# A change to a kernel

A Trainium2 kernel in raw Bass. Each change is traced through the code before it is run; then its result is given, and at the end why.

## The inputs

The reference program's inputs, by name, type and shape:

~~~text
x: float32 [4, 2048, 512]
ctx_1024: float32 [4, 154, 512]
g_xattn: float32 [1]
g_ffn: float32 [1]
L0_xattn_Wq: float32 [512, 512]
L0_xattn_Wk: float32 [512, 512]
L0_xattn_Wv: float32 [512, 512]
L0_xattn_Wo: float32 [512, 512]
L0_ffn_W_r: float32 [512, 512]
L0_ffn_W_k: float32 [512, 512]
L0_ffn_W_v: float32 [512, 512]
L0_ffn_mu_r: float32 [512]
L0_ffn_mu_k: float32 [512]
~~~

## The kernel

This version passes the check below. Parts that the changes do not touch are left out, as marked.

~~~python
from contextlib import ExitStack
import concourse.bass as bass
from concourse import mybir
F32 = mybir.dt.float32
F32R = mybir.dt.float32r
F16 = mybir.dt.float16
ALU = mybir.AluOpType
ACT = mybir.ActivationFunctionType
AX = mybir.AxisListType
HI, LO = 0, 1
PRODUCTS = ((HI, HI), (HI, LO), (LO, HI))
def flamingo_block(nc, x, ctx_columns, g_xattn, g_ffn, Wq, Wk, Wv, Wo, W_r, W_k, W_v, mu_r, mu_k, out):
    B, T, D = x.shape
    H = 16
    DH = D // H
    P = 128
    C = D // P
    G = H // 4
    N = 512
# ... lines 20 to 22 left out
    S = 154
    TAIL = 32
    OVER = P + TAIL - S
    SCALE = float(DH) ** -0.5
    EPS = 1e-5
    assert D == C * P == 512 and DH == 32 and C == G == TT and P < S <= P + TAIL and T % N == 0 and B == 4
    x_tiles = x.rearrange("b (n t p) d -> (b n) t p d", t=TT, p=P)
    x_strips = x.rearrange("b (n a t s) d -> (b n) a s t d", a=4, t=TT, s=TAIL)
    out_tiles = out.rearrange("b (n t p) d -> (b n) t p d", t=TT, p=P)
    k_scratch = nc.dram_tensor("k_scratch", [B, P, 2, G, P], F32, kind="Internal").ap()
    kt_scratch = nc.dram_tensor("kt_scratch", [P, 2, G, B * TAIL], F32, kind="Internal").ap()
    v_scratch = nc.dram_tensor("v_scratch", [B, P, 2, D], F16, kind="Internal").ap()
    xt_scratch = nc.dram_tensor("xt_scratch", [2, P, N // TAIL, 2 * TAIL], F32, kind="Internal").ap()
    vt_scratch = nc.dram_tensor("vt_scratch", [B, TAIL, 2, D], F16, kind="Internal").ap()
    with ExitStack() as ctx:
# ... lines 38 to 41 left out
        def sem(name):
            return ctx.enter_context(nc.semaphore(name))
        def as_loaded(name):
            with nc.sbuf_tensor(f"{name}_loaded", [P, 2, C, N], F32) as whole:
                return whole[:, LO, :, :]
# ... lines 47 to 50 left out
        with nc.sbuf_tensor("p_even", [P, 4, 2, N], F16) as p_even:
# ... lines 52 to 63 left out
        k_tail = sb("k_tail", [P, 2, G, 4, TAIL], F32R)
        v_main = sb("v_main", [P, 2, D], F16)
        v_tail = sb("v_tail", [P, 2, G, 4, TAIL], F16)
        ones_main = sb("ones_main", [P, DH], F16)
        ones_tail = sb("ones_tail", [P, 4, DH], F16)
        xa = sb("xa", [P, TT, D], F32)
        x1 = sb("x1", [P, TT, D], F32)
        pq = sb("pq", [P, 5, 2, N], F16)
        p_even_tail = sb("p_even_tail", [P, 2, N], F16)
        place = sb("place", [P, 8, N], F32)
# ... lines 74 to 81 left out
        carry = sb("carry", [P, C], F32)
        mu = sb("mu", [P, 2, C], F32)
        gate = sb("gate", [P, 4], F32)
        gate_tanh = sb("gate_tanh", [P, 2], F32)
        stats = sb("stats", [P, 2, TT, 6], F32)
        stats_last = sb("stats_last", [P, 2, 6], F32)
        mv = sb("mv", [P, 2, TT, 2], F32)
        ve = sb("ve", [P, 2, TT], F32)
        rstd = sb("rstd", [P, 2, TT], F32)
        nm = sb("nm", [P, 2, TT], F32)
        nb = sb("nb", [P, 2, TT], F32)
        eps = sb("eps", [P, 1], F32)
        recip = sb("recip", [P, N // 32], F32)
        def p_place(ffn, g, n):
# ... lines 96 to 101 stand in the diff
        attn32 = place[:, 5, :]
        diff = place[:, 4:8, :]
        xn2 = (xa[:, 0, :], xa[:, 1, :])
        xn1 = (place[:, 6, :], place[:, 7, :])
        turned = [xa[:, 2 * h:2 * h + 2, :].rearrange("p t n -> p (t n)").rearrange("p (k t s) -> p k t s", t=2, s=TAIL) for h in range(2)]
        xnT_part = [xnT[:, n, :, :].rearrange("p c (a h n) -> p c a h n", a=4, h=2) for n in range(2)]
        xnT_loaded_part = xnT_loaded.rearrange("p c (a h n) -> p c a h n", a=4, h=2)
        q32 = (xa[:, 2, :], xa[:, 3, :], xa[:, 2, :], xa[:, 3, :])
        xk_end, xr_end = xnT, buf4
        k2_end = [place[:, c % 2, N // 2 * (c // 2):N // 2 * (c // 2 + 1)] for c in range(C)]
        th_end = [buf3_loaded[:, t, :] for t in range(TT)]
        s_bank = [psum(f"s_bank{n}") for n in range(4)]
        o_bank, d_bank = psum("o_bank"), psum("d_bank")
        g_bank = [psum(f"g_bank{n}") for n in range(2)]
# ... lines 116 to 132 left out
        k_loaded, v_loaded = sem("k_loaded"), sem("v_loaded")
# ... lines 134 to 137 left out
        out_stored = [sem(f"out_stored{t}") for t in range(TT)]
        bn_ready, mean_ready, var_eps_ready, rstd_ready, norm_ready = (
            [sem(f"{n}{which}") for which in (1, 2)]
            for n in ("bn_ready", "mean_ready", "var_eps_ready", "rstd_ready", "norm_ready"))
        dve_small = sem("dve_small")
        xn1_ready = sem("xn1_ready")
        xn2_ready = sem("xn2_ready")
        xT_done, xT_hi, xT_lo = sem("xT_done"), sem("xT_hi"), sem("xT_lo")
        xT_turned, xT_stored = sem("xT_turned"), sem("xT_stored")
        xT_lo_pool = sem("xT_lo_pool")
        xT_loaded = [sem(f"xT_loaded{h}") for h in range(2)]
        q_done, q_hi, q_copied, q_lo = sem("q_done"), sem("q_hi"), sem("q_copied"), sem("q_lo")
        max_done = sem("max_done")
        reduced = sem("reduced")
        mT_done, mT_ready = sem("mT_done"), sem("mT_ready")
        scores_done = sem("scores_done")
        p_hi, p_full, p_lo = sem("p_hi"), sem("p_full"), sem("p_lo")
        av_done = sem("av_done")
        d_turned, recip_ready, recip_spread, attn32_ready = (
            sem(n) for n in ("d_turned", "recip_ready", "recip_spread", "attn32_ready"))
        attn_hi, attn_lo = sem("attn_hi"), sem("attn_lo")
        wo_done, x1_ready = sem("wo_done"), sem("x1_ready")
        x2_done, x2_ready = sem("x2_done"), sem("x2_ready")
        x2_first, carry_ready = sem("x2_first"), sem("carry_ready")
        diff_ready = sem("diff_ready")
        xn2_last, x2_half = sem("xn2_last"), sem("x2_half")
        wo_half, x1_half, bn_half, mean_last, aggregated, var_last = (
            sem(n) for n in ("wo_half", "x1_half", "bn_half", "mean_last", "aggregated", "var_last"))
        diff_last = [sem("diff_last01"), sem("diff_last23")]
        xk_mixed, xk_hi = sem("xk_mixed"), sem("xk_hi")
        xr_mixed, xr_hi = sem("xr_mixed"), sem("xr_hi")
        xk_lo, xr_lo = sem("xk_lo"), sem("xr_lo")
        k_done, k2_ready, k2_hi, k2_lo = (sem(n) for n in ("k_done", "k2_ready", "k2_hi", "k2_lo"))
# ... lines 171 to 174 left out
        score_bank = [s_bank[n % 4] for _ in range(G) for n in range(5)]
        ROUNDS = [[(g, t) for t in range(3)] for g in range(3)] + [[(g, 3) for g in range(3)], [(3, t) for t in range(3)], [(3, 3)]]
        MAX_UNITS = 4 * len(ROUNDS)
        LAST = BLOCKS - 1
        xT_bank = [d_bank, s_bank[1], s_bank[2], s_bank[3]]
        x2_bank = [(o_bank, d_bank)[t % 2] for t in range(TT)]
        mT_bank = o_bank
        xk_bank = [(o_bank, d_bank)[c % 2] for c in range(C)]
        xr_bank = [d_bank, d_bank, o_bank, d_bank]
        K_BANK = R_BANK = V_BANK = WO_BANK = [g_bank[n] for n in (0, 1, 0, 1)]
        HALF = N // 2
        K_END = s_bank[0:2] + s_bank[3:4] + g_bank[0:1]
        R_END = [g_bank[1], d_bank, g_bank[1], d_bank]
        V_END = [s_bank[2], o_bank, s_bank[0], s_bank[1]]
        V3_END = s_bank[2]
        MIX_END = [s_bank[2], o_bank]
# ... lines 191 to 197 stand in the diff
        gate_of = {len(early): gate[:, 2:3], len(early) + 2: gate[:, 3:4]}
        EARLY_UNITS, ALL_UNITS = C * len(early), C * len(weights)
        def units(n):
            return range(C * n, C * n + C)
        ctx_loaded_at, ctx_parts = (buf3_loaded, xnT_loaded), (buf3, xnT)
        TILES, FIRST_TILE = (2, 3), (0, 2)
        KV = [(0, "k", g) for g in range(G)] + [(0, "v", m) for m in range(2)] + [
            (1, "k", 0), (1, "k", 1), (1, "v", 0), (1, "k", 2), (1, "v", 1), (1, "k", 3), (1, "v", 2)]
        KV_UNITS, FIRST_LATER = len(KV), G + 2
        LATER_STORES = [16 * (B - 1) if kind == "k" else 16 for _, kind, _ in KV[G + 2:]]
        kv_bank = s_bank[0:3] + s_bank[0:1] + [o_bank, d_bank] + [g_bank[n % 2] for n in range(7)]
        k_stage = place[:, 0:3, :].rearrange("p a n -> p (a n)").bitcast(F32R).rearrange("p (h s n) -> p h s n", h=2, s=2)
        first_keys = x1[:, :, :].bitcast(F32R).rearrange("p a n -> p (a n)").rearrange("p (s g n) -> p s g n", s=2, g=G)
        def v_stage(m):
            return place[:, (4, 7, 6)[m], :].bitcast(F16).rearrange("p (s n) -> p s n", s=2)
        def kv_place(u, part):
            item, kind, n = KV[u]
            if kind == "v":
                return v_stage(n)[:, part, :]
# ... lines 217 to 224 left out
        def half(h):
            return slice(HALF * h, HALF * h + HALF)
# ... lines 227 to 234 left out
        def _(sp):
            def load_weight(u, signal):
                sp.dma_start(w_loaded(u), weights[u // C][0][P * (u % C):P * (u % C) + P, :]).then_inc(signal, 16)
            def load_ctx(item):
                first, last = P * FIRST_TILE[item], P * (FIRST_TILE[item] + TILES[item])
                sp.dma_start(ctx_loaded_at[item][:, :, 0:last - first],
                             ctx_columns[:, first:last].rearrange("(c p) n -> p c n", p=P)).then_inc(ctx_loaded[item], 16)
            def load_first_keys():
                sp.wait_ge(kv_hi, G)
                sp.wait_ge(kv_lo, G)
                made = first_keys.bitcast(F32)
                sp.dma_start(k_all[:, :, 0:P].bitcast(F32), made[:, HI, :, P:2 * P]).then_inc(k_loaded, 16)
                sp.dma_start(k_low[:, :, :].bitcast(F32), made[:, LO, :, P:2 * P]).then_inc(k_loaded, 16)
            def store_first_keys():
                sp.dma_start(kt_scratch, first_keys[:, :, :, 0:P].bitcast(F32)).then_inc(k_stored, 16)
                sp.dma_start(k_scratch[0], first_keys[:, :, :, P:2 * P].bitcast(F32)).then_inc(k_stored, 16)
            def load_first_values():
                sp.wait_ge(kv_hi, G + 2)
# ... lines 253 to 259 stand in the diff
                sp.dma_start(v_scratch[0], v_stage(1)).then_inc(v_stored, 16)
            def store_later(n):
                u = FIRST_LATER + n
                _, kind, m = KV[u]
                sp.wait_ge(kv_hi, u + 1)
                sp.wait_ge(kv_lo, u + 1)
                if kind == "k":
                    for b in range(1, B):
                        sp.dma_start(k_scratch[b, :, :, m, :], k_stage[:, m % 2, :, P * (b - 1):P * b].bitcast(F32)).then_inc(later_stored[n], 16)
                else:
                    sp.dma_start(v_scratch[m + 1], v_stage(m)).then_inc(later_stored[n], 16)
            def load_xa(i, t):
                sp.dma_start(xa[:, t, :], x_tiles[i, t]).then_inc(xa_loaded[t], 16)
            def load_strips(i):
                for a in range(4):
                    rows = slice(DH * a, DH * a + DH)
                    sp.dma_start(xa[rows, :, :], x_strips[i, a]).then_inc(xa_loaded[a], 16)
            def store_turned(i, h):
                sp.wait_ge(xT_turned, i * TT - 2 + 2 * h)
                sp.dma_start(xt_scratch[h], xa[:, 2 * h:2 * h + 2, :].rearrange("p t n -> p (t n)").rearrange("p (k n) -> p k n", n=2 * TAIL)).then_inc(xT_stored, 16)
            def load_turned(i, h):
                sp.wait_ge(xT_stored, i * 32 - 16 + 16 * h)
                squares = xt_scratch[h].rearrange("(a r) (c b) n -> b r c a n", a=4, b=4)
                for b in range(4):
                    rows = slice(DH * b, DH * b + DH)
                    sp.dma_start(xnT_loaded_part[rows, :, :, h, :], squares[b]).then_inc(xT_loaded[h], 16)
            def load_x1(i, t):
                sp.dma_start(x1[:, t, :], x_tiles[i, t]).then_inc(x1_loaded[t], 16)
            def load_keys(i):
                later(sp, scores_done, i * SCORE_UNITS)
                b = i // PER_BATCH
                sp.dma_start(k_all[:, :, 0:P].bitcast(F32), k_scratch[b, :, HI, :, :]).then_inc(k_loaded, 16)
                sp.dma_start(k_all[:, :, P:S].bitcast(F32), kt_scratch[:, HI, :, bass.ds(b * TAIL + OVER, S - P)]).then_inc(k_loaded, 16)
                sp.dma_start(k_low[:, :, :].bitcast(F32), k_scratch[b, :, LO, :, :]).then_inc(k_loaded, 16)
                for j in range(4):
                    rows = slice(DH * j, DH * j + DH)
                    sp.dma_start(k_tail[rows, :, :, j, :].bitcast(F32), kt_scratch[rows, :, :, bass.ds(b * TAIL, TAIL)]).then_inc(k_loaded, 16)
            def load_values(i):
                later(sp, av_done, i * G)
# ... lines 299 to 305 stand in the diff
                sp.dma_start(out_tiles[i, t], x1[:, t, :] if t < TT - 1 else kept).then_inc(out_stored[t], 16)
            def keep_x1(i):
                later(sp, out_stored[TT - 1], 16 * i)
                sp.wait_ge(xn2_last, i + 1)
                sp.dma_start(kept, x1[:, TT - 1, :]).then_inc(x1_kept, 16)
            load_ctx(0)
            for u in range(C):
                load_weight(u, early_loaded[u])
            for t in range(TT):
                load_xa(0, t)
            for u in range(C, 2 * C):
                load_weight(u, early_loaded[u])
            for col, g in enumerate((g_xattn, g_ffn)):
                sp.dma_start(gate[:, col:col + 1], g.rearrange("(a n) -> a n", a=1).to_broadcast([P, 1])).then_inc(small_loaded, 16)
            for n, m in enumerate((mu_r, mu_k)):
# ... lines 321 to 332 left out
            def step(i, ffn, pre):
# ... lines 334 to 356 left out
                else:
# ... lines 358 to 360 left out
                    sp.wait_ge(k_loaded, 16 * (K_LOADS - FIRST_TAILS))
                    sp.wait_ge(first_tails, FIRST_TAILS)
# ... lines 363 to 388 left out
                sp.wait_ge(out_stored[t], 16 * BLOCKS)
        @block.gpsimd
        def _(pool):
            done = [0]
            def link(ins):
                done[0] += 1
                ins.then_inc(chain["pool"], 1)
                pool.wait_ge(chain["pool"], done[0])
            link(nc.gpsimd.memset(ident[:, :], 0.0))
            link(nc.gpsimd.affine_select(out=ident[:, :], in_=ident[:, :], compare_op=ALU.not_equal, fill=1.0,
                                         base=0, pattern=[[-1, P]], channel_multiplier=1))
            nc.gpsimd.memset(flag[:, :], 1.0).then_inc(ident_ready, 1)
            heads = place[:, 6, :].rearrange("p (g j s) -> p g j s", g=G, j=4)
            link(nc.gpsimd.memset(place[:, 6, :], 0.0))
# ... lines 403 to 414 stand in the diff
            nc.gpsimd.affine_select(out=tail_rows[:, :], in_=tail_rows[:, :], compare_op=ALU.is_ge, fill=0.0,
                                    base=DH - 1, pattern=[[DH, B]], channel_multiplier=-1).then_inc(tails_ready, 1)
            pool.wait_ge(heads_ready, 1)
            link(nc.gpsimd.memset(eps[:, :], EPS))
            pool.wait_ge(ident_ready, 1)
            link(nc.gpsimd.memset(flag[:, 0:BLOCKS:PER_BATCH], 0.0))
            link(nc.gpsimd.memset(carry[:, :], 0.0))
            link(nc.gpsimd.memset(mm[:, :], 0.0))
            link(nc.gpsimd.memset(k_tail[:].bitcast(F32), 0.0))
            nc.gpsimd.memset(v_tail[:, :, :, :, :], 0.0).then_inc(consts_ready, 1)
            def norm(which, i, t):
                n = i * TT + t + 1
                last = which == 1 and t == TT - 1
                summed = n if which == 0 else i * (TT - 1) + t + 1
                if last:
                    pool.wait_ge(var_last, i + 1)
                else:
                    pool.wait_ge(mean_ready[which], 2 * summed)
                    nc.gpsimd.tensor_tensor(ve[:, which, t:t + 1], mv[:, which, t, 1:2], eps[:, :], ALU.add).then_inc(var_eps_ready[which], 1)
                    pool.wait_ge(var_eps_ready[which], summed)
                nc.gpsimd.tensor_tensor(rstd[:, which, t:t + 1], ve[:, which, t:t + 1], minus_half[:, :], ALU.pow).then_inc(rstd_ready[which], 1)
                if last:
# ... lines 437 to 443 left out
            def difference(i, t):
# ... lines 445 to 448 left out
                tokens, before = slice(1 + P * t, 1 + P * t + P), slice(P * t, P * t + P)
                nc.gpsimd.tensor_tensor(diff[:, :, before], x2[:, :, tokens], x2[:, :, before], ALU.subtract).then_inc(diff_ready, 1)
            def xT_low_half(i, h, part):
                chunks, n = slice(2 * part, 2 * part + 2), i * TT + 2 * h + part + 1
                pool.wait_ge(xT_hi, n)
                nc.gpsimd.tensor_tensor(xnT_part[LO][:, chunks, :, h, :], xnT_loaded_part[:, chunks, :, h, :],
                                        xnT_part[HI][:, chunks, :, h, :].bitcast(F32), ALU.subtract).then_inc(xT_lo_pool, 1)
            def difference_last(i):
                pool.wait_ge(x2_ready, (i + 1) * TT)
                pool.wait_ge(xk_mixed, i * C + 2)
                nc.gpsimd.tensor_tensor(diff[:, 2:4, N - P:N], x2[:, 2:4, N - P + 1:N + 1], x2[:, 2:4, N - P:N],
                                        ALU.subtract).then_inc(diff_last[1], 1)
            def q_low(i, g):
                pool.wait_ge(q_copied, i * G + g + 1)
                nc.gpsimd.tensor_tensor(buf4[:, LO, g, :], q32[g], buf4[:, HI, g, :].bitcast(F32), ALU.subtract).then_inc(q_lo, 1)
# ... lines 464 to 466 left out
            def k2_low(i, c):
                pool.wait_ge(k2_hi, i * C + c + 1)
                nc.gpsimd.tensor_tensor(buf1[:, LO, c, :], k2[c % 2], buf1[:, HI, c, :].bitcast(F32), ALU.subtract).then_inc(k2_lo, 1)
            def attn_low(i, g):
                pool.wait_ge(attn_hi, i * G + g + 1)
                nc.gpsimd.tensor_tensor(buf3[:, LO, g, :], attn32, buf3[:, HI, g, :].bitcast(F32), ALU.subtract).then_inc(attn_lo, 1)
            def output(i, t):
# ... lines 474 to 476 left out
                rows = x1[:, t, :] if t < TT - 1 else kept
                nc.gpsimd.tensor_tensor(rows, th[t % 2], rows, ALU.add).then_inc(out_ready, 1)
# ... lines 479 to 482 left out
            def ctx_low_later():
                for m in range(TILES[1]):
                    parts, tokens = ctx_parts[1], slice(P * m, P * m + P)
                    pool.wait_ge(ctx_hi, FIRST_TILE[1] + m + 1)
                    nc.gpsimd.tensor_tensor(parts[:, LO, :, tokens], ctx_loaded_at[1][:, :, tokens], parts[:, HI, :, tokens].bitcast(F32),
                                            ALU.subtract).then_inc(ctx_lo_pool, 1)
            def weight_low(some):
                for u in some:
                    pool.wait_ge(w_hi, u + 1)
                    nc.gpsimd.tensor_tensor(w_part(u, LO), w_loaded(u), w_part(u, HI).bitcast(F32), ALU.subtract).then_inc(w_lo_pool, 1)
# ... lines 493 to 499 left out
            for j in range(4):
                rows = slice(DH * j, DH * j + DH)
                nc.gpsimd.tensor_copy(k_tail[rows, :, :, j, :], made[rows, :, :, 0:TAIL]).then_inc(first_tails, 1)
                pool.wait_ge(first_tails, j + 1)
            nc.gpsimd.tensor_copy(k_all[:, :, P:S], made[:, HI, :, OVER:TAIL]).then_inc(first_tails, 1)
            pool.wait_ge(first_tails, FIRST_TAILS)
# ... lines 506 to 566 left out
            for h in range(2):
                for c in range(C):
# ... lines 569 to 572 left out
                    nc.gpsimd.tensor_tensor(buf1[:, LO, c, half(h)], k2_end[c], buf1[:, HI, c, half(h)].bitcast(F32),
                                            ALU.subtract).then_inc(k2_lo, 1)
            for t in range(TT - 1):
                pool.wait_ge(u_ready, LAST * TT + t + 2)
                nc.gpsimd.tensor_tensor(x1[:, t, :], th_end[t], x1[:, t, :], ALU.add).then_inc(out_ready, 1)
        @block.scalar
        def _(act):
            def high(dst, src, done):
                nc.scalar.activation(dst, src, ACT.Copy).then_inc(done, 1)
            def weight_high(u):
# ... lines 583 to 587 left out
                if u // C in gate_of:
                    act.wait_ge(dve_small, 3)
                    nc.scalar.activation(w_part(u, HI), src, ACT.Copy, scale=gate_of[u // C]).then_inc(w_hi, 1)
                else:
                    high(w_part(u, HI), src, w_hi)
            def ctx_high(item):
                act.wait_ge(ctx_loaded[item], 16)
                for m in range(TILES[item]):
                    tokens = slice(P * m, P * m + P)
                    high(ctx_parts[item][:, HI, :, tokens], ctx_loaded_at[item][:, :, tokens], ctx_hi)
            def kv_high(u):
# ... lines 599 to 602 left out
                elif (item, kind, n) == (1, "v", 0):
                    act.wait_ge(v_stored, 32)
                    act.wait_ge(v_loaded, 16 * V_LOADS)
                if (item, kind, n) == (0, "v", 0):
                    act.wait_ge(mask_ready, 1)
                    nc.scalar.activation(kv_place(u, HI), kv_product(u), ACT.Copy, scale=mask[:, :]).then_inc(kv_hi, 1)
# ... lines 609 to 613 left out
            def norm1(i, t):
                act.wait_ge(norm_ready[0], i * TT + t + 1)
                nc.scalar.activation(xa[:, t, :], xa[:, t, :], ACT.Identity, bias=nb[:, 0, t:t + 1],
                                     scale=rstd[:, 0, t:t + 1]).then_inc(xn1_ready, 1)
# ... lines 618 to 621 left out
            def norm1_turn(i, t):
# ... lines 623 to 625 left out
                nc.scalar.activation(xn1[t % 2], xa[:, t, :], ACT.Identity, bias=nb[:, 0, t:t + 1],
                                     scale=rstd[:, 0, t:t + 1]).then_inc(xn1_ready, 1)
            def xT_high_half(i, h, part):
                act.wait_ge(xT_loaded[h], (i - 1) * 64)
                act.wait_ge(av_done, i * G - 1)
                chunks = slice(2 * part, 2 * part + 2)
                high(xnT_part[HI][:, chunks, :, h, :], xnT_loaded_part[:, chunks, :, h, :], xT_hi)
            def norm2(i, t, turned):
# ... lines 634 to 638 left out
                nc.scalar.activation(xn2[t % 2], x1[:, t, :], ACT.Identity, bias=nb[:, 1, t:t + 1],
                                     scale=rstd[:, 1, t:t + 1]).then_inc(xn2_ready, 1)
# ... lines 641 to 654 left out
                nc.scalar.activation(q32[g], Q_BANK[g][:, :], ACT.Copy).then_inc(q_copied, 1)
            def q_split(i, g, loop, turned=False):
                q_high(i, g, loop)
                q_copy(i, g, turned)
            def k2_high(i, c):
                act.wait_ge(k2_ready, i * C + c + 1)
                high(buf1[:, HI, c, :], k2[c % 2], k2_hi)
            def k_relu(i, c):
                act.wait_ge(k_done, i * C + c + 1)
                later(act, k2_lo, i * C)
                nc.scalar.activation(k2[c], K_BANK[c][:, :], ACT.Relu).then_inc(relu_ready[0], 1)
            def exps(i, g, n, ffn):
                m = 5 * g + n
# ... lines 668 to 674 stand in the diff
                if t >= 2:
                    act.wait_ge(out_ready, i * TT + t - 1)
                else:
                    act.wait_ge(k2_lo, i * C + 1)
                    act.wait_ge(xr_mixed, i * C + 1)
                nc.scalar.activation(th[t % 2], bank[t][:, :], ACT.Tanh, scale=0.5).then_inc(th_ready, 1)
            def attn_high(i, g):
                act.wait_ge(attn32_ready, i * G + g + 1)
                high(buf3[:, HI, g, :], attn32, attn_hi)
            def x2_copy(i, t):
                act.wait_ge(x2_done, i * TT + t + 1)
                later(act, r_done, i * TT)
                dst, src = x2[:, :, 1 + P * t:1 + P * t + P], x2_bank[t][:, :].rearrange("p (c n) -> p c n", c=C)
# ... lines 688 to 820 left out
            def end_tanh(t):
                act.wait_ge(r_done, LAST * TT + t + 1)
                nc.scalar.activation(th_end[t], R_END[t][:, :], ACT.Tanh, scale=0.5).then_inc(th_ready, 1)
# ... lines 824 to 857 left out
        def _(dve):
            def low(dst, src, hi, done):
                nc.vector.tensor_tensor(dst, src, hi.bitcast(F32), ALU.subtract).then_inc(done, 1)
            dve.wait_ge(heads_ready, 1)
            nc.vector.tensor_copy(negsel[:, :, :].rearrange("p g n -> p (g n)"), place[:, 6, :]).then_inc(dve_small, 1)
            def weight_low(units):
                for u in units:
                    dve.wait_ge(w_hi, u + 1)
                    if u // C in gate_of:
                        nc.vector.scalar_tensor_tensor(w_part(u, LO), w_loaded(u), gate_of[u // C], w_part(u, HI).bitcast(F32),
                                                       ALU.mult, ALU.subtract).then_inc(w_lo, 1)
                    else:
                        low(w_part(u, LO), w_loaded(u), w_part(u, HI), w_lo)
            def ctx_low():
                for m in range(TILES[0]):
                    parts, tokens = ctx_parts[0], slice(P * m, P * m + P)
                    dve.wait_ge(ctx_hi, m + 1)
                    low(parts[:, LO, :, tokens], ctx_loaded_at[0][:, :, tokens], parts[:, HI, :, tokens], ctx_lo)
            def kv_low_part(u):
                dve.wait_ge(kv_hi, u + 1)
                if KV[u] == (0, "v", 0):
                    nc.vector.scalar_tensor_tensor(kv_place(u, LO), kv_product(u), mask[:, :], kv_place(u, HI),
                                                   ALU.mult, ALU.subtract).then_inc(kv_lo, 1)
                elif KV[u][1] == "v":
                    nc.vector.tensor_tensor(kv_place(u, LO), kv_product(u), kv_place(u, HI), ALU.subtract).then_inc(kv_lo, 1)
                else:
                    low(kv_place(u, LO), kv_product(u), kv_place(u, HI), kv_lo)
            def moments(which, i, t, src):
                nc.vector.bn_stats(stats[:, which, t, :], src).then_inc(bn_ready[which], 1)
                dve.wait_ge(bn_ready[which], i * TT + t + 1)
                nc.vector.tensor_scalar(nm[:, which, t:t + 1], stats[:, which, t, 1:2], stats[:, which, t, 4:5], -0.5,
                                        ALU.add, ALU.mult).then_inc(mean_ready[which], 1)
# ... lines 890 to 911 left out
            def xT_low(i, t):
                dve.wait_ge(xT_hi, i * TT + t + 1)
                cols = slice(P * t, P * t + P)
                src = xT_bank[t][:, :].rearrange("p (c n) -> p c n", c=C)
                nc.vector.tensor_tensor(xnT[:, LO, :, cols], src, xnT[:, HI, :, cols].bitcast(F32), ALU.subtract).then_inc(xT_lo, 1)
            def turn(i, t):
                h = t // 2
                dve.wait_ge(xn1_ready, i * TT + 2 * h + 2)
                nc.vector.transpose(turned[h][:, :, t % 2, :], xn1[t % 2].rearrange("p (k s) -> p k s", s=TAIL)).then_inc(xT_turned, 1)
            def xT_low_part(i):
                dve.wait_ge(xT_hi, i * TT + 3)
                nc.vector.tensor_tensor(xnT_part[LO][:, 0:2, :, 1, :], xnT_loaded_part[:, 0:2, :, 1, :],
                                        xnT_part[HI][:, 0:2, :, 1, :].bitcast(F32), ALU.subtract).then_inc(xT_lo, 1)
            def reduce_max(i, r, heads=range(4)):
                (g, t), pairs = ROUNDS[r][0], len(ROUNDS[r])
                for j in heads:
                    if r == j == 0:
                        later(dve, mT_done, i)
                    dve.wait_ge(max_done, i * MAX_UNITS + 4 * r + j + 1)
                    scores = s_bank[j][:, 0:S * pairs].rearrange("p (n s) -> p n s", n=pairs)
                    column, stride = TAIL * j + 4 * t + g, 4 if ROUNDS[r][-1][1] > t else 1
                    maxima = mm[:, column:column + stride * (pairs - 1) + 1:stride]
                    nc.vector.reduce_max(maxima, scores, AX.X).then_inc(reduced, 1)
# ... lines 935 to 941 stand in the diff
                if g:
                    dve.wait_ge(attn_lo, i * G + g)
                else:
                    later(dve, xr_mixed, i * C)
                nc.vector.transpose(attn32, d_bank[:, :]).then_inc(d_turned, 1)
                dve.wait_ge(d_turned, n)
                nc.vector.reciprocal(recip[:, :], attn32.rearrange("p (q r) -> p q r", r=32)[:, :, 0]).then_inc(recip_ready, 1)
                dve.wait_ge(recip_ready, n)
                nc.vector.transpose(attn32, recip[:, :, None].to_broadcast([P, N // 32, 32])).then_inc(recip_spread, 1)
                dve.wait_ge(recip_spread, n)
                nc.vector.tensor_tensor(attn32, o_bank[:, :], attn32, ALU.mult).then_inc(attn32_ready, 1)
            def k_relu(i, c, bank=K_BANK):
                dve.wait_ge(k_done, i * C + c + 1)
                dve.wait_ge(k2_lo, i * C + c - 1)
                nc.vector.tensor_scalar(k2[c % 2], bank[c][:, :], 0.0, None, ALU.max).then_inc(relu_ready[1], 1)
            def gated(i, t, bank):
                dve.wait_ge(th_ready, i * TT + t + 1)
                dve.wait_ge(v_done, i * TT + t + 1)
                nc.vector.scalar_tensor_tensor(th[t % 2], th[t % 2], 1.0, bank[:, :], ALU.add, ALU.mult).then_inc(u_ready, 1)
            def residual(i, t, whole=True):
                dve.wait_ge(x1_loaded[t], 16 * (i + 1))
                dve.wait_ge(wo_done, i * TT + t + 1)
                nc.vector.tensor_tensor(x1[:, t, :], WO_BANK[t][:, :], x1[:, t, :], ALU.add).then_inc(x1_ready, 1)
# ... lines 965 to 969 left out
            def aggregate_last(i, values, first, second):
                nc.vector.tensor_scalar(nm[:, 1, TT - 1:TT], first, second, -0.5, ALU.add, ALU.mult).then_inc(mean_last, 1)
                nc.vector.bn_aggr(mv[:, 1, TT - 1, :], values).then_inc(aggregated, 1)
                dve.wait_ge(aggregated, i + 1)
                nc.vector.tensor_scalar(ve[:, 1, TT - 1:TT], mv[:, 1, TT - 1, 1:2], EPS, None, ALU.add).then_inc(var_last, 1)
            def residual_last(i):
                t = TT - 1
                dve.wait_ge(x1_loaded[t], 16 * (i + 1))
                for h in range(2):
# ... lines 979 to 982 left out
                    nc.vector.tensor_tensor(x1[:, t, half(h)], WO_LAST[h][:, half(h)], x1[:, t, half(h)],
                                            ALU.add).then_inc((x1_half, x1_ready)[h], 1)
# ... lines 985 to 992 left out
            def norm2_last(i):
# ... lines 994 to 996 left out
                nc.vector.tensor_scalar(xn2[t % 2], x1[:, t, :], mv[:, 1, t, 0:1], rstd[:, 1, t:t + 1],
                                        ALU.subtract, ALU.mult).then_inc(xn2_last, 1)
            def difference_last(i):
                dve.wait_ge(x2_half, i + 1)
                nc.vector.tensor_tensor(diff[:, 0:2, N - P:N], x2[:, 0:2, N - P + 1:N + 1], x2[:, 0:2, N - P:N],
                                        ALU.subtract).then_inc(diff_last[0], 1)
# ... lines 1003 to 1006 left out
            def mix_k(i, c):
# ... lines 1008 to 1015 left out
                nc.vector.scalar_tensor_tensor(xk_bank[c][:, :], diff[:, c, :], mu[:, 1, c:c + 1], x2[:, c, 0:N], ALU.mult, ALU.add).then_inc(xk_mixed, 1)
            def mix_r(i, c, queries=True):
# ... lines 1018 to 1023 left out
                nc.vector.scalar_tensor_tensor(xr_bank[c][:, :], diff[:, c, :], mu[:, 0, c:c + 1], x2[:, c, 0:N], ALU.mult, ALU.add).then_inc(xr_mixed, 1)
            def mix_low(i, dst, c, src, hi_ready, lo_ready):
                dve.wait_ge(hi_ready, i * C + c + 1)
                low(dst[:, LO, c, :], src[c][:, :], dst[:, HI, c, :], lo_ready)
# ... lines 1028 to 1143 left out
            def end_difference(part):
                dve.wait_ge(x2_ready, LAST * TT + 2)
                chunks = slice(2 * part, 2 * part + 2)
                nc.vector.tensor_tensor(diff[:, chunks, P:2 * P], x2[:, chunks, P + 1:2 * P + 1], x2[:, chunks, P:2 * P],
                                        ALU.subtract).then_inc(diff_last[part], 1)
            def end_mix(h, c, m, column, mixed_ready):
# ... lines 1150 to 1155 left out
                nc.vector.scalar_tensor_tensor(MIX_END[c % 2][:, half(h)], diff[:, c, half(h)], mu[:, column, c:c + 1],
                                               x2[:, c, half(h)], ALU.mult, ALU.add).then_inc(mixed_ready, 1)
# ... lines 1158 to 1161 left out
            def end_low(dst, h, c, hi_ready, lo_ready):
                dve.wait_ge(hi_ready, halves(h) + c + 1)
                low(dst[:, LO, c, half(h)], MIX_END[c % 2][:, half(h)], dst[:, HI, c, half(h)], lo_ready)
# ... lines 1165 to 1168 left out
            def end_gated(t):
                dve.wait_ge(th_ready, LAST * TT + t + 1)
                dve.wait_ge(v_done, LAST * TT + t + 1)
                nc.vector.scalar_tensor_tensor(th_end[t], th_end[t], 1.0, V_END[t][:, :], ALU.add, ALU.mult).then_inc(u_ready, 1)
# ... lines 1173 to 1209 left out
            nc.vector.tensor_tensor(kept, th_end[TT - 1], kept, ALU.add).then_inc(out_last, 1)
        @block.tensor
        def _(pe):
            def product(dst, stationary, moving, chunks, before=None):
                for c in range(chunks):
                    if before:
                        before(c)
                    for n, (s, m) in enumerate(PRODUCTS):
                        ins = nc.tensor.matmul(dst, stationary(s, c), moving(m, c), start=(c, n) == (0, 0),
                                               stop=(c, n) == (chunks - 1, len(PRODUCTS) - 1))
                return ins
            def transposed(dst, tiles):
                for n, tile in enumerate(tiles):
                    ins = nc.tensor.transpose(dst[:, P * n:P * n + P], tile, ident[:, :])
                return ins
            def cols(n):
                return slice(P * n, P * n + P)
            def rows(j):
                return slice(DH * j, DH * j + DH)
# ... lines 1229 to 1249 left out
            def xT(i, t):
# ... lines 1251 to 1253 left out
                elif i:
                    pe.wait_ge(p_lo, SCORE_UNITS - 4 + t)
                transposed(xT_bank[t], [xa[:, t, cols(c)] for c in range(C)]).then_inc(xT_done, 1)
            def maxima(i, r, first=False):
                if r == 0:
                    pe.wait_ge(k_loaded, 16 * K_LOADS * (i + 1) - 16 * FIRST_TAILS)
                    if isinstance(i, int) and i == 0:
                        pe.wait_ge(first_tails, FIRST_TAILS)
                    later(pe, p_lo, i * SCORE_UNITS)
                else:
                    pe.wait_ge(reduced, i * MAX_UNITS + 4 * r)
                if not first and r == 4:
                    pe.wait_ge(x1_half, i)
                pe.wait_ge(q_hi, i * G + ROUNDS[r][-1][0] + 1)
                for n, (g, t) in enumerate(ROUNDS[r]):
                    for j in range(4):
                        ins = nc.tensor.matmul(s_bank[j][:, S * n:S * n + S], buf4[rows(j), HI, g, cols(t)], k_all[rows(j), g, :],
                                               start=True, stop=True)
                        if n == len(ROUNDS[r]) - 1:
                            ins.then_inc(max_done, 1)
# ... lines 1274 to 1280 left out
            def query_half(i, g, h):
                for n, (s, m) in enumerate(((HI, HI), (LO, HI), (HI, LO))):
                    if m == LO and g == 0:
# ... lines 1284 to 1286 left out
                    elif m == LO and h:
                        maxima(i + 1, 0)
                    for c in range(C):
                        ins = nc.tensor.matmul(tokens_of(Q_BANK[g][:, :], h), WqT[:, s, c, cols(g)], tokens_of(xnT[:, m, c, :], h), start=(n, c) == (0, 0),
                                               stop=(n, c) == (len(PRODUCTS) - 1, C - 1))
                if h:
                    ins.then_inc(q_done, 1)
# ... lines 1294 to 1297 left out
            def head_scores(i, g):
                if g:
                    pe.wait_ge(p_lo, i * SCORE_UNITS + 5 * g)
                pe.wait_ge(q_lo, i * G + g + 1)
                for k, (s, q) in enumerate(PRODUCTS):
                    for j in range(4):
                        keys = k_all[rows(j), g, 0:P] if s == HI else k_low[rows(j), g, :]
                        nc.tensor.matmul(s_bank[j][:, :], keys, buf4[rows(j), q, g, :], start=k == 0, stop=False)
                if g == 0:
                    pe.wait_ge(mT_ready, i + 1)
                for j in range(4):
                    nc.tensor.matmul(s_bank[j][:, :], negsel[rows(j), g, DH * j:DH * j + 1].to_broadcast([DH, P]), mT[rows(j), :],
                                     start=False, stop=True).then_inc(scores_done, 1)
            def tail_scores(i, g):
                pe.wait_ge(p_lo, i * SCORE_UNITS + 5 * g + 1)
                for k, (s, q) in enumerate(PRODUCTS):
                    nc.tensor.matmul(s_bank[0][:, :], k_tail[:, s, g, :, :].rearrange("p j s -> p (j s)"), buf4[:, q, g, :],
                                     start=k == 0, stop=False)
                nc.tensor.matmul(s_bank[0][:, :], negsel[:, g, :], mT[:, :], start=False, stop=True).then_inc(scores_done, 1)
            def values(i, g, by_pe):
                pe.wait_ge(p_lo, i * SCORE_UNITS + 5 * g + 5)
                later(pe, attn32_ready, i * G + g)
                if g == 0:
                    pe.wait_ge(v_loaded, 16 * V_LOADS * (i + 1))
# ... lines 1322 to 1339 stand in the diff
                    if before:
                        before(c)
                    if t == 0:
                        pe.wait_ge(attn_lo, i * G + c + 1)
                if t >= 2:
                    pe.wait_ge(x1_ready, i * TT + t - 1)
                elif pre:
                    pe.wait_ge(q_copied, (i + 1) * G + t + 2)
                elif t == 0:
                    pe.wait_ge(u_ready, i * TT)
                else:
                    pe.wait_ge(th_ready, i * TT)
                if t < TT - 1 or not pre:
                    product(WO_BANK[t][:, :], lambda s, c: buf3[:, s, c, cols(t)], lambda m, c: WoT[:, m, c, :], C, whole).then_inc(wo_done, 1)
# ... lines 1354 to 1368 left out
            def ffn_k(i, columns, before=None, rows_of=range(C)):
# ... lines 1370 to 1373 left out
                for e in rows_of:
# ... lines 1375 to 1377 left out
                    for c in columns:
                        if e == 0 and c == 1:
                            pe.wait_ge(u_ready, i * TT + 1)
                        for n, (s, m) in enumerate(PRODUCTS):
                            ins = nc.tensor.matmul(K_BANK[c][:, :], WkT2[:, s, e, cols(c)], buf3[:, m, e, :],
                                                   start=(e, n) == (0, 0), stop=(e, n) == (C - 1, len(PRODUCTS) - 1))
                        if e == C - 1:
                            ins.then_inc(k_done, 1)
# ... lines 1386 to 1398 left out
            def v_product(i, t, bank, before=None):
                if t == 0:
                    pe.wait_ge(k2_lo, (i + 1) * C)
                product(bank[:, :], lambda s, c: buf1[:, s, c, cols(t)], lambda m, c: WvT2[:, m, c, :], C, before).then_inc(v_done, 1)
# ... lines 1403 to 1410 left out
            for n, (s, m) in enumerate(((HI, HI), (LO, HI), (HI, LO))):
                if m == LO:
                    pe.wait_ge(xT_lo, TT)
                for c in range(C):
                    ins = nc.tensor.matmul(Q_BANK[0][:, :], WqT[:, s, c, cols(0)], xnT[:, m, c, :], start=(n, c) == (0, 0),
                                           stop=(n, c) == (len(PRODUCTS) - 1, C - 1))
            ins.then_inc(q_done, 1)
# ... lines 1418 to 1516 left out
            def end_k(h, before):
# ... lines 1518 to 1521 left out
                for e in range(C):
                    before(e)
                    pe.wait_ge(xk_lo, halves(h) + e + 1)
                    for c in range(C):
                        for n, (s, m) in enumerate(PRODUCTS):
                            ins = nc.tensor.matmul(K_END[c][:, half(h)], WkT2[:, s, e, cols(c)], xk_end[:, m, e, half(h)],
                                                   start=(e, n) == (0, 0), stop=(e, n) == (C - 1, len(PRODUCTS) - 1))
                        if e == C - 1:
                            ins.then_inc(k_done, 1)
# ... lines 1531 to 1580 left out
~~~

## The check

Each version is built for the chip and then run in the instruction-level simulator with its race detector on. The run must end, and the outputs must be finite and agree with the reference within bounds. A version can fail by a data race, a semaphore race, a deadlock, NaN or inf, wrong values, a read of memory that it has not written, or a refusal by the build. The simulator fills memory that was never written with NaN and refuses most reads of bytes that still belong to an earlier tile. The race detector takes semaphore waits and drains, with what follows from them, as order. Queue order serves between TensorE's matmuls and transposes, except in the row-tile case below; on another engine it does not order a compute instruction's write after an earlier compute instruction's read, whatever the distance. It also counts as data races, when nothing orders them, two engines on one PSUM bank and 32-partition quadrant, reads included; two matmuls from different row tiles of one tiling mode into one bank and quadrant; and two Pool instructions in which different Q7 cores both read or both write the same 16 partitions, the cores being counted from each operand's start partition. A wait on an engine's compute instruction covers its earlier compute instructions. Most reads of SBUF or PSUM bytes last written under another tensor's name are refused, padding included.

## Change 1, to the kernel above

~~~diff
--- before.py
+++ after.py
@@ -96,6 +96,7 @@
             if ffn and g % 2 == 0:
                 return p_even[:, n, :, :] if n < 4 else p_even_tail[:, :, :]
             return pq[:, n, :, :]
+        tail_halves = (slice(0, 2 * DH), slice(2 * DH, P))
         k2 = (place[:, 0, :], place[:, 1, :])
         th = (place[:, 4, :], place[:, 2, :])
         kept = place[:, 3, :]
@@ -191,7 +192,7 @@
         X2_END = [o_bank, d_bank, d_bank, d_bank]
         WO_LAST = [s_bank[0], g_bank[1]]
         Q_BANK = [g_bank[n] for n in (1, 0, 1, 0)]
-        K_LOADS, V_LOADS, FIRST_TAILS = 7, 5, 5
+        K_LOADS, V_LOADS, FIRST_TAILS = 7, 9, 5
         early = ((Wk, buf1, buf1_loaded), (Wq, WqT, WqT_loaded), (Wv, buf2, buf2_loaded))
         late = ((Wo, WoT, WoT_loaded), (W_k, WkT2, WkT2_loaded), (W_v, WvT2, WvT2_loaded), (W_r, WrT, WrT_loaded))
         weights = early + late
@@ -253,7 +254,10 @@
                 sp.wait_ge(kv_lo, G + 2)
                 for j in range(4):
                     rows = slice(DH * j, DH * j + DH)
-                    sp.dma_start(v_tail[rows, :, :, j, :], v_stage(0)[0:TAIL, :, :].rearrange("r s (g j d) -> r s g j d", g=G, j=4)[:, :, :, j, :]).then_inc(v_loaded, 16)
+                    other = slice(DH * ((j + 2) % 4), DH * ((j + 2) % 4) + DH)
+                    tails = v_stage(0)[0:TAIL, :, :].rearrange("r s (g j d) -> r s g j d", g=G, j=4)
+                    sp.dma_start(v_tail[rows, :, :, j, :], tails[:, :, :, j, :]).then_inc(v_loaded, 16)
+                    sp.dma_start(v_tail[other, HI, :, j, :], tails[:, HI, :, j, :]).then_inc(v_loaded, 16)
                 sp.dma_start(v_main[:, :, :], v_stage(1)).then_inc(v_loaded, 16)
             def store_first_values():
                 sp.dma_start(vt_scratch.rearrange("b r s n -> (b r) s n"), v_stage(0)).then_inc(v_stored, 16)
@@ -299,7 +303,10 @@
                 b = i // PER_BATCH
                 for j in range(4):
                     rows = slice(DH * j, DH * j + DH)
-                    sp.dma_start(v_tail[rows, :, :, j, :], vt_scratch[b].rearrange("r s (g j d) -> r s g j d", g=G, j=4)[:, :, :, j, :]).then_inc(v_loaded, 16)
+                    other = slice(DH * ((j + 2) % 4), DH * ((j + 2) % 4) + DH)
+                    tails = vt_scratch[b].rearrange("r s (g j d) -> r s g j d", g=G, j=4)
+                    sp.dma_start(v_tail[rows, :, :, j, :], tails[:, :, :, j, :]).then_inc(v_loaded, 16)
+                    sp.dma_start(v_tail[other, HI, :, j, :], tails[:, HI, :, j, :]).then_inc(v_loaded, 16)
                 sp.dma_start(v_main[:, :, :], v_scratch[b]).then_inc(v_loaded, 16)
             def store_out(i, t):
                 sp.wait_ge(out_ready, i * TT + t + 1)
@@ -403,12 +410,21 @@
             link(nc.gpsimd.affine_select(out=heads, in_=heads, compare_op=ALU.not_equal, fill=-1.0,
                                          base=0, pattern=[[-1, G], [-TAIL, 4], [0, TAIL]], channel_multiplier=1))
             nc.gpsimd.memset(minus_half[:, :], -0.5).then_inc(heads_ready, 1)
+            ones_further = place[:, 5, 0:2 * DH].bitcast(F16).rearrange("p (j d) -> p j d", j=4)
             link(nc.gpsimd.memset(ones_main[:, :], 1.0))
             link(nc.gpsimd.memset(ones_tail[:, :, :], 1.0))
             link(nc.gpsimd.affine_select(out=ones_tail[:, :, :], in_=ones_tail[:, :, :], compare_op=ALU.is_ge, fill=0.0,
                                          base=-OVER, pattern=[[-DH, 4], [0, DH]], channel_multiplier=1))
             link(nc.gpsimd.affine_select(out=ones_tail[:, :, :], in_=ones_tail[:, :, :], compare_op=ALU.is_ge, fill=0.0,
                                          base=DH - 1, pattern=[[DH, 4], [0, DH]], channel_multiplier=-1))
+            for first, last, base in ((0, 2, -2 * DH), (2, 4, 0)):
+                further = ones_further[:, first:last, :]
+                link(nc.gpsimd.memset(further, 1.0))
+                link(nc.gpsimd.affine_select(out=further, in_=further, compare_op=ALU.is_ge, fill=0.0,
+                                             base=base - OVER, pattern=[[-DH, 2], [0, DH]], channel_multiplier=1))
+                link(nc.gpsimd.affine_select(out=further, in_=further, compare_op=ALU.is_ge, fill=0.0,
+                                             base=DH - 1 - base, pattern=[[DH, 2], [0, DH]], channel_multiplier=-1))
+            link(nc.gpsimd.tensor_tensor(ones_tail[:, :, :], ones_tail[:, :, :], ones_further, ALU.add))
             link(nc.gpsimd.memset(tail_rows[:, :], 1.0))
             link(nc.gpsimd.affine_select(out=tail_rows[:, :], in_=tail_rows[:, :], compare_op=ALU.is_ge, fill=0.0,
                                          base=-OVER, pattern=[[-DH, B]], channel_multiplier=1))
@@ -668,7 +684,12 @@
                 bank = score_bank[m]
                 act.wait_ge(scores_done, i * SCORE_UNITS + m + 1)
                 later(act, av_done, i * G + g - 1 if ffn else i * G + g)
-                nc.scalar.activation(p_place(ffn, g, n)[:, HI, :], bank[:, :], ACT.Exp, scale=SCALE).then_inc(p_hi, 1)
+                place = p_place(ffn, g, n)
+                if n < 4:
+                    nc.scalar.activation(place[:, HI, :], bank[:, :], ACT.Exp, scale=SCALE).then_inc(p_hi, 1)
+                else:
+                    for tile, rows in enumerate(tail_halves):
+                        nc.scalar.activation(place[rows, tile, :], bank[rows, :], ACT.Exp, scale=SCALE).then_inc(p_hi, 1)
                 nc.scalar.activation(bank[:, :], bank[:, :], ACT.Exp, scale=SCALE).then_inc(p_full, 1)
             def tanh_r(i, t, bank=R_BANK):
                 act.wait_ge(r_done, i * TT + t + 1)
@@ -935,7 +956,13 @@
             def p_low(i, g, n, ffn):
                 dve.wait_ge(p_full, i * SCORE_UNITS + 5 * g + n + 1)
                 place = p_place(ffn, g, n)
-                nc.vector.tensor_tensor(place[:, LO, :], score_bank[5 * g + n][:, :], place[:, HI, :], ALU.subtract).then_inc(p_lo, 1)
+                bank = score_bank[5 * g + n]
+                if n < 4:
+                    nc.vector.tensor_tensor(place[:, LO, :], bank[:, :], place[:, HI, :], ALU.subtract).then_inc(p_lo, 1)
+                else:
+                    for tile, rows in enumerate(tail_halves):
+                        ins = nc.vector.tensor_tensor(place[tail_halves[1 - tile], tile, :], bank[rows, :], place[rows, tile, :], ALU.subtract)
+                    ins.then_inc(p_lo, 1)
             def attend(i, g):
                 n = i * G + g + 1
                 dve.wait_ge(av_done, n)
@@ -1322,18 +1349,19 @@
                     later(pe, x2_ready, i * TT)
                 elif g == G - 1 and by_pe:
                     pe.wait_ge(xT_lo, TT + 1)
-                for n in range(2):
-                    for k, (s, q) in enumerate(PRODUCTS):
-                        for j in range(4):
-                            v = v_main[:, s, DH * (4 * g + j):DH * (4 * g + j + 1)] if n == 0 else v_tail[:, s, g, j, :]
-                            nc.tensor.matmul(o_bank[rows(j), :], v, p_place(not by_pe, g, 4 if n else j)[:, q, :],
-                                             start=(n, k) == (0, 0), stop=(n, k) == (1, 2))
-                for n in range(2):
-                    for q in (HI, LO):
-                        for j in range(4):
-                            one = ones_main[:, :] if n == 0 else ones_tail[:, j, :]
-                            ins = nc.tensor.matmul(d_bank[rows(j), :], one, p_place(not by_pe, g, 4 if n else j)[:, q, :],
-                                                   start=(n, q) == (0, HI), stop=(n, q) == (1, LO))
+                places = [p_place(not by_pe, g, n) for n in range(5)]
+                for k, (s, q) in enumerate(PRODUCTS):
+                    for j in range(4):
+                        nc.tensor.matmul(o_bank[rows(j), :], v_main[:, s, DH * (4 * g + j):DH * (4 * g + j + 1)], places[j][:, q, :],
+                                         start=k == 0, stop=False)
+                for s in (HI, LO):
+                    for j in range(4):
+                        nc.tensor.matmul(o_bank[rows(j), :], v_tail[:, s, g, j, :], places[4][:, j // 2, :], start=False, stop=s == LO)
+                for q in (HI, LO):
+                    for j in range(4):
+                        nc.tensor.matmul(d_bank[rows(j), :], ones_main[:, :], places[j][:, q, :], start=q == HI, stop=False)
+                for j in range(4):
+                    ins = nc.tensor.matmul(d_bank[rows(j), :], ones_tail[:, j, :], places[4][:, j // 2, :], start=False, stop=True)
                 ins.then_inc(av_done, 1)
             def project(i, t, pre, before=None):
                 def whole(c):
~~~

### Trace

1. Hunks in order.
- `tail_halves`: rows 0:64 and 64:128.
- `V_LOADS` goes from 5 to 9.
- `load_first_values`: four extra DMAs into `v_tail[other, HI, :, j, :]` on `v_loaded`.
- `load_values`: the same, from `vt_scratch`.
- Pool set-up: `ones_further` in `place[:, 5, 0:64]` as F16, added into `ones_tail`.
- `exps`: unit 4 becomes two 64-row Exps, each incrementing `p_hi`.
- `p_low`: unit 4 becomes two subtractions whose output is moved by 64 partitions, with one `p_lo`.
- `values`: the matmuls are regrouped into `o_bank` and `d_bank`, with fewer on the tail.

2. Layout of unit 4. The tail bank holds head j in rows 32j to 32j+31. Exp tile 0 writes `place[0:64, 0]`, tile 1 writes `place[64:128, 1]`. `p_low` tile 0 writes `place[64:128, 0]` from `bank[0:64]` and `place[0:64, 0]`; tile 1 writes `place[0:64, 1]` from rows 64:128. So tile j//2 holds the high part of head j at 32j and its low part at 32·((j+2)%4). All 128 rows of both tiles are written before PE reads them.

3. Does v match that layout? For j=0 the rows are 0:32 and `other` is 64:96; j=1 gives 96:128, j=2 gives 0:32, j=3 gives 32:64. `v_tail[:, HI, g, j]` carries v high at both places, so one matmul over `places[4][:, j // 2, :]` gives high×high plus high×low. The LO matmul has v low only at 32j, giving low×high. Every other row of column j is zero from `memset(v_tail...)`, and those rows face finite values. The same three products remain.

4. Denominator. OVER = 128+32−154 = 6. For `(0, 2, -64)` the first select keeps p ≥ 70+32j and the second p ≤ 95+32j: rows 70..95 and 102..127. For `(2, 4, 0)` it keeps 6..31 and 38..63. These are the `other` strips less six overlapping rows. They are disjoint from the old ones of the same j, so the sum is 0 or 1, and one matmul adds high and low parts.

5. Storage of `ones_further`: 64 fp32 words are 128 fp16 values, 4×32, and each half is memset before its selects. Pool instructions here are not ordered across dependent uses by the queue, but each goes through `link`, which waits on its own increment. All operands start at partition 0, so each Q7 core stays on its own partitions. Is `place[:, 5]` live elsewhere then? `k_stage` takes 0:3, `v_stage` takes 4, 7, 6, `heads` takes 6, `kept` takes 3. Row 5 becomes `attn32` or `diff` only in the blocks, after attention data that depends on Pool's later `tails_ready` and `consts_ready`. `attn32` is rewritten by `nc.vector.transpose(attn32, d_bank[:, :])` before use, under the name `place` in both cases.

6. Load counts. Each batch issues 4×2+1 = 9 DMAs, 144 on the semaphore. PE waits `16 * V_LOADS * (i + 1)`, ACT waits `16 * V_LOADS` before refilling the stage: 144 for the first batch, 288 for the second. The Trainium skill's DMA page says that only the full count means all data landed, and every printed wait is at a whole batch. The next batch follows `later(sp, av_done, i * G)`, which is after PE passed the previous wait. Destinations are disjoint: within column j the two row strips differ, and columns differ between j. Source shape [32, G, 32] equals the destination shape. The zeroing memset was already ahead of writes into this tensor, and the new DMAs come after the same waits; the line tying `consts_ready` to SP is among those left out.

7. Does the doubled `p_hi` spoil a threshold? Per head group it now rises by 6 rather than 5. No printed line waits on `p_hi`; `p_low` waits `p_full`, still one per unit (5g+n+1), and PE waits `p_lo`, still one per unit. The ACT wait on `p_full` covers both partial Exps before it. A wait in left-out lines cannot be judged.

8. The in-place Exp on ACT. `activation(bank[:, :], bank[:, :], ...)` writes the bank after `activation(place[rows, tile, :], bank[rows, :], ...)` read it, with no wait between them. Under the stated rule queue order does not order that write after the read, which would be a race. The old version has the very same pair, one full read followed by the full write, and its printed lines hold no wait either, so the detector evidently admits this pair on one engine in one bank. The new reads cover the same bytes in two halves, with the same columns. The second half stands next to the write just as the old read did. A detector that exempts only identical patterns would differ here; no line settles that, so it stays a residual risk.

9. `p_low` on VectorE. Reads: `bank[rows]` in PSUM and `place[rows, tile]` in SBUF, so only one PSUM input and one SBUF input, both starting in one quadrant. The two-SBUF-input quadrant hazard does not apply. The output starts at 64 or 0 with 64 partitions; the Trainium skill's Vector page treats the output's start quadrant separately from those of the inputs. First write `[64:128, 0]`, second read `[64:128, 1]`: no shared byte, so there is no hazard between the two. Only the second increments `p_lo`; a wait on it covers the first. No SBUF byte is written by both ACT and VectorE. Reuse is protected through ACT's `later(act, av_done, ...)`, then `p_full`.

10. PSUM banks. ACT holds `s_bank[0]` for unit 4 through `p_full`; DVE reads both halves before `p_lo`; `head_scores` for g waits `5 * g` and thus comes after both. PE never overlaps them on this bank.

11. `values`. `pe.wait_ge(p_lo, i*SCORE_UNITS + 5*g + 5)` is kept, as are the waits on `attn32_ready` and `v_loaded`. Per j the output is quadrant j, `start` on k==0 only, then accumulation, `stop` on s==LO. In `d_bank`, start is at HI=0 and stop at the ones_tail matmul. Each `first_mm` clears only its own quadrant of the bank. Contraction is over all 128 rows, so these are column tiles, not row tiles, and may share a bank. The last matmul increments `av_done` once per g. `rows(j)` still means PE's function, and `place` in `exps` is local.

12. Forecast. Counts, masks and products close. The riskiest new access is the partition-moved low part `place[tail_halves[1 - tile], tile, :]`, closed by `ins.then_inc(p_lo, 1)` with PE's wait on 5g+5. The remaining risk is step 8 and unseen waits on `p_hi`. The version is expected to pass.

Verdict before the run: it passes the check (chance of passing: 81 in 100).

### Result

The version failed with a data race.

~~~text
RaceCondition: Single-core race (core 0)
WRITE(s_bank0) without proper synchronization with prior op READ(s_bank0) which is Activation instruction #67, but this WRITE is only synchronized with Activation instructions through #59.
Prior Instruction I-1029 : ACT Activation wait:S[scores_done]>=5 out=[dt.float16@pq_set+4096:[[5120, 64], [1, 512]]] in=[dt.float32@s_bank0_set:[[512, 64], [1, 512]], 0, 0.1767766952966369, 0] func=ActivationFunctionType.Exp  update:S[p_hi]++1
Current Instruction I-1031 : ACT Activation out=[dt.float32@s_bank0_set:[[512, 128], [1, 512]]] in=[dt.float32@s_bank0_set:[[512, 128], [1, 512]], 0, 0.1767766952966369, 0] func=ActivationFunctionType.Exp  update:S[p_full]++1
~~~

## Trying a fix

Step 8 named this fault as its residual risk: `I-1029`, Activation #67, is the rows 0:64 read of `s_bank0`; `I-1031` is the full in-place Exp, synchronized only through #59. The repair needs an ACT wait covering both half reads before that write.

~~~diff
--- before.py
+++ after.py
@@ -690,5 +690,7 @@
                 else:
                     for tile, rows in enumerate(tail_halves):
-                        nc.scalar.activation(place[rows, tile, :], bank[rows, :], ACT.Exp, scale=SCALE).then_inc(p_hi, 1)
+                        ins = nc.scalar.activation(place[rows, tile, :], bank[rows, :], ACT.Exp, scale=SCALE)
+                    ins.then_inc(p_hi, 1)
+                    act.wait_ge(p_hi, i * SCORE_UNITS + m + 1)
                 nc.scalar.activation(bank[:, :], bank[:, :], ACT.Exp, scale=SCALE).then_inc(p_full, 1)
             def tanh_r(i, t, bank=R_BANK):
~~~

The second half Exp alone increments `p_hi`, restoring one count per unit, and the wait for `i * SCORE_UNITS + m + 1` covers both half reads before the bank is overwritten. It cannot wait on a later instruction if units run in order, as the `p_full` thresholds require. A left-out increment of `p_hi` or another hidden race, likely in the moved low parts or set-up, remains the risk; the fault itself should be closed. Chance of passing: 84 in 100.

The patched version passed the check.

The pass confirms that a wait on both half reads removes the reported race and that no other fault appears in the simulator; the patched version was not run on a chip. The patch cures the fault: `p_hi` rises once per unit again, and the wait of unit 4 covers the first half through the second. That no left-out line increments `p_hi` was a guess.

## Why change 1 failed

The deciding rule is the check's: off TensorE, queue order does not order a compute instruction's write after an earlier compute instruction's read.

The kernel before the change has the same unwaited order, but with one 128-row read, and no printed wait protected it. Units 0 to 3 still have it in the failing and the patched version. Likely the in-place Exp's own read of the identical 128-row region stands in for the earlier read, and a 64-row read does not match it. This is inferred from the two results.

Chip harm is not settled (not run). The PSUM page calls ScalarE's queue strict FIFO, but the ScalarE page says back-to-back ACTIVATEs overlap by about 93 ns.

The trace in hindsight. Step 8 found the right pair and the right rule, then talked itself out of it: "The old version has the very same pair, one full read followed by the full write". The pair was not the same. The old read was `bank[:, :]`, 128 rows, equal to the write's own read; the new ones are `bank[rows, :]` with `tail_halves` of 64 rows.

The step inferred an exemption from a passing version and extended it to a different access shape, although it noted that an exemption for identical patterns would differ here. The changed lines of `exps` show both shapes and no `act.wait_ge` after the loop, and the stated rule has no exemption, so the race could be forecast.

Step 12 then ranked the moved low part as the riskiest access, and step 8's residual risk got too little weight. The first access to doubt was the in-place Exp after two half reads. The masks of step 4 and the counts of steps 6 and 7 recount correctly. Step 7 misnames one engine: the printed wait on `p_full` is VectorE's `dve.wait_ge(p_full, ...)` in `p_low`, not ACT's. It orders VectorE after ACT's Exps and does nothing between ACT's own reads and its write.

To carry over. When one read before an in-place overwrite on an engine other than TensorE is split into partial reads, check for a semaphore wait or a drain that covers those reads before the write; a full-size pair that passes unwaited does not vouch for the partial one.
